# A change to a kernel

A Trainium2 kernel in raw Bass. Each change is traced through the code before it is run; then its result is given, and at the end why.

## The inputs

The reference program's inputs, by name, type and shape:

~~~text
x: float32 [16, 128, 128]
ctx_1024: float32 [16, 128, 128]
g_xattn: float32 [4]
g_ffn: float32 [4]
L0_xattn_W_proj: float32 [128, 128]
L0_xattn_b_proj: float32 [128]
L0_ffn_Wg: float32 [128, 8]
L0_ffn_W1: float32 [8, 128, 256]
L0_ffn_W2: float32 [8, 128, 256]
L0_ffn_W3: float32 [8, 256, 128]
L1_xattn_gamma_x: float32 [128]
L1_xattn_beta_x: float32 [128]
L1_xattn_gamma_l: float32 [128]
L1_xattn_beta_l: float32 [128]
L1_xattn_Wq: float32 [128, 512]
L1_xattn_Wkv: float32 [128, 1024]
L1_xattn_Wo: float32 [512, 128]
L1_ffn_router_w: float32 [16, 128]
L1_ffn_router_bias: float32 [16]
L1_ffn_up_proj: float32 [16, 128, 64]
L1_ffn_gate_proj: float32 [16, 128, 64]
L1_ffn_down_proj: float32 [16, 64, 128]
L1_ffn_sh_gate: float32 [128, 128]
L1_ffn_sh_up: float32 [128, 128]
L1_ffn_sh_down: float32 [128, 128]
L2_xattn_W_q: float32 [128, 128]
L2_xattn_b_q: float32 [128]
L2_xattn_W_k: float32 [128, 128]
L2_xattn_b_k: float32 [128]
L2_xattn_W_v: float32 [128, 128]
L2_xattn_b_v: float32 [128]
L2_xattn_W_out: float32 [128, 128]
L2_xattn_b_out: float32 [128]
L2_ffn_W_r: float32 [128, 128]
L2_ffn_W_k: float32 [128, 128]
L2_ffn_W_v: float32 [128, 128]
L2_ffn_mu_r: float32 [128]
L2_ffn_mu_k: float32 [128]
L3_xattn_Wq: float32 [128, 128]
L3_xattn_bq: float32 [128]
L3_xattn_Wk: float32 [128, 128]
L3_xattn_bk: float32 [128]
L3_xattn_Wv: float32 [128, 128]
L3_xattn_bv: float32 [128]
L3_xattn_Wo: float32 [128, 128]
L3_xattn_bo: float32 [128]
L3_ffn_Wr: float32 [8, 128]
L3_ffn_W1: float32 [8, 512, 128]
L3_ffn_b1: float32 [8, 512]
L3_ffn_W2: float32 [8, 128, 512]
L3_ffn_b2: float32 [8, 128]
~~~

## The kernel

This version passes the check below. Parts that the changes do not touch are left out, as marked.

~~~python
import concourse.bass as bass
from concourse import mybir
from contextlib import ExitStack
import numpy as np
FP32 = mybir.dt.float32
BF16 = mybir.dt.bfloat16
FP32R = mybir.dt.float32r
U32 = mybir.dt.uint32
I32 = mybir.dt.int32
ALU = mybir.AluOpType
ACT = mybir.ActivationFunctionType
AX = mybir.AxisListType
B, T, D = 16, 128, 128
# ... lines 14 to 19 left out
INNER = L1H * L1D
# ... lines 21 to 26 left out
SHARE = B * T
REGIONS = (E0 + 1, E1 + 1)
# ... lines 29 to 47 left out
    at, out = 0, {}
# ... lines 49 to 52 left out
def split(ap, b):
    return ap.rearrange("p (a b) -> p a b", b=b)
# ... lines 55 to 57 left out
def at(tile, b):
    if isinstance(b, int):
        return tile[:, b, :]
    return tile[:, bass.ds(b, 1), :].rearrange("p o n -> p (o n)")
def wait(eng, sem, value):
    if not isinstance(value, int) or value > 0:
        eng.wait_ge(sem, value)
# ... lines 65 to 68 left out
def walk(eng, stages):
    lags = [lag for _, lag in stages]
    for t in range(min(lags), max(lags) + B):
        for stage, lag in stages:
            if 0 <= t - lag < B:
                stage(t - lag, (t - lag) % 2)
# ... lines 75 to 82 left out
        self.nc, self.core, self.held, self.following, self.cleared = nc, core, [], [], False
    def new(self, prefix, text, following=False):
        made = [self.nc.alloc_semaphore(f"{prefix}_{name}") for name in text.split()]
        if following:
            self.following += made
        else:
            self.held += made
        return made
# ... lines 91 to 100 left out
        self.cleared = True
# ... lines 102 to 105 left out
def set_up(nc, ctx, k, a):
    def sb(name, shape, dt=FP32):
        return ctx.enter_context(nc.sbuf_tensor(name, shape, dt))
    k.x = sb("x_tok", [T, B, D])
    k.ctx = sb("ctx_tok", [T, B, D])
    k.ctxT = sb("ctx_feat", [D, B, T])
    k.xT = sb("xhat_feat", [D, B, T])
    k.rows_t = sb("rows", [128, width(ROWS)])
    k.rows = views(k.rows_t, ROWS)
    k.cols_t = sb("cols", [128, width(COLS)])
    k.cols = views(k.cols_t, COLS)
# ... lines 117 to 145 left out
    k.omu = sb("one_minus_mu", [128, 2])
# ... lines 147 to 152 left out
    k.to = sb("block_to", [T, RING], U32)
    k.small = sb("small", [128, 256])
    k.bank = ctx.enter_context(nc.psum_tensor("banks", [128, 8, 512], FP32))
def scratch(nc, ctx, k):
    k.e, k.pT, k.work, k.mid = (ctx.enter_context(nc.sbuf_tensor(name, shape, FP32)) for name, shape in (
# ... lines 158 to 172 left out
    t.past = p[0:n_experts, 0:t.blocks]
    t.over_limit = p[0:n_experts, 64:64 + SHARE // T]
    t.need, t.coef = p[0:n_experts, 96:97], p[0:n_experts, 97:98]
    t.mix = split(p[:, 128:128 + 3 * B], B)
# ... lines 177 to 276 left out
def load_block(nc, sems, k, a, ld):
    s = Semaphores()
    (s.zeroed, s.tanh, s.transposed, s.ctxT, s.ready, s.empty, s.order) = sems.new("load", """
        zeroed tanh transposed ctxT ready empty order""")
    c, rows = k.c, k.rows
    with nc.Block() as block:
# ... lines 283 to 303 left out
        def _(pe):
            pe.wait_ge(ld.consts, 16)
            pe.wait_ge(ld.rows, 32)
            for b in range(B):
                if b % 4 == 0:
                    pe.wait_ge(ld.ctx[b // 4], 16)
                last = nc.tensor.transpose(k.bank[:, b // 4, (b % 4) * T:(b % 4 + 1) * T], k.ctx[:, b, :], c["ident"])
# ... lines 311 to 346 left out
def small_head_attention(nc, sems, k, tag, src, masked, project, w_out, tg, tgb, w_gate, n_gate, ld, a, following=None):
# ... lines 348 to 350 left out
     s.ctxs, s.qkv, s.max, s.recip, s.biased, s.padded, s.kept) = sems.new(tag, """
        q keys shifted scores ots added logits_out xs2 otr exp pT ptr o oTp xh2 xT2 xh kT v xTp vpad pv
        oT out logits xhT ctxs qkv max recip biased padded kept""")
    c, cols = k.c, k.cols
    bank = k.bank
    MA, MB, PT = 6, 7, 4
    w = k.work
    qT = split(w[:, 0:256], T)
    kx = w[:, 1024:2048].rearrange("p (s j t) -> p s j t", s=2, j=HG)
    vpad = w[:, 2048:3072].rearrange("p (s h c) -> p s h c", s=2, h=NH)
    xh = split(w[:, 3072:3328], D)
    xhT = split(w[:, 3328:3584], T)
    kT = split(w[:, 3584:3840], T)
    ctxs = split(w[:, 3840:4096], T)
# ... lines 365 to 375 left out
    if w_gate is not None:
        routing_names(sems, tag, s)
        choose, place, rank, begin, count, mark, send = routing_steps(nc, k, s, ld, n_gate, 0)
# ... lines 379 to 384 left out
    with nc.Block() as block:
        @block.sync
        def _(sp):
            sems.clear_last(sp)
            if not project:
                half = SHARE // 128 * LINE // 2
                for part, region in enumerate([k.regions[0]] * REGIONS[0] + [k.regions[1]] * REGIONS[1]):
# ... lines 392 to 396 left out
                    from_ = (part if part <= E0 else part - REGIONS[0]) * SHARE
# ... lines 398 to 412 left out
        def _(pe):
            def scores(first):
                def stage(b, sl):
# ... lines 416 to 421 left out
                    for g in range(first, first + 2):
                        rows_ = slice(32 * g, 32 * g + 32)
                        last = nc.tensor.matmul(bank[:, g, :], qT[rows_, sl, :],
# ... lines 425 to 428 left out
            def output_transpose(b, sl):
# ... lines 430 to 434 left out
                for g in range(NG):
                    last = nc.tensor.transpose(bank[:, MB, g * 128:(g + 1) * 128], ots[:, g * 128:(g + 1) * 128],
                                               c["ident"])
                last.then_inc(s.otr, 1)
            def probs(first):
                def stage(b, sl):
                    wait(pe, s.exp, b + 1)
                    for g in range(first, first + 2):
# ... lines 443 to 445 left out
                        for j in range(HG):
                            h = g * HG + j
                            last = nc.tensor.transpose(bank[:, PT + g % 2, j * T:(j + 1) * T],
# ... lines 449 to 464 left out
            def in_T(b, sl):
# ... lines 466 to 473 left out
            def pv(b, sl):
                wait(pe, s.pT, b * NG + NG)
                wait(pe, s.vpad, b + 1)
                for g in range(NG):
                    for j in range(HG):
                        h = g * HG + j
                        last = nc.tensor.matmul(bank[32 * j:32 * j + 32, PT, g * T:(g + 1) * T], vpad[:, sl, h, :],
# ... lines 481 to 489 left out
            def qkv(b, sl):
# ... lines 491 to 504 left out
        def _(dve):
# ... lines 506 to 535 left out
            def stats_in(b, sl):
# ... lines 537 to 541 left out
            def norm_in(b, sl):
# ... lines 543 to 554 left out
            def values(b, sl):
# ... lines 556 to 566 left out
        def _(pool):
            pool.wait_ge(s.padded, 2)
            def dev_in(b, sl):
# ... lines 570 to 608 left out
        def _(act):
# ... lines 610 to 626 left out
            def in_T(b, sl):
# ... lines 628 to 656 left out
def latent_attention(nc, sems, k, ld, following):
# ... lines 658 to 660 left out
     s.logits, s.inv, s.max, s.nmax, s.xh, s.kept) = sems.new("a1", """
        ch lh v inT q k_ctx k_lat exp scores k1 kvT k2 t1 k3 t2 q1 v1 norm pT oT ptr pv added logits_out
        out xh2 xs2 xT2 logits inv max nmax xh kept""")
    c, cols, bank, w = k.c, k.cols, k.bank, k.work
    MA, MB, PT = 6, 7, 4
    qT = w[:, 0:1024].rearrange("p (s h t) -> p s h t", s=2, h=L1P)
    kT = w[:, 2048:4096].rearrange("p (s h t) -> p s h t", s=2, h=L1P)
# ... lines 668 to 672 left out
    ch, xh, lh, xh2, xs2 = (split(m[:, n * 256:(n + 1) * 256], 128) for n in range(5))
# ... lines 674 to 679 left out
    choose, place, rank, begin, count, mark, send = routing_steps(nc, k, s, ld, E1, 1)
# ... lines 681 to 689 left out
    with nc.Block() as block:
# ... lines 691 to 695 left out
        def _(pe):
            def in_T(b, sl):
# ... lines 698 to 702 left out
            def scores(half):
                def stage(b, sl):
# ... lines 705 to 708 left out
                    for p in range(2 * half, 2 * half + 2):
                        for par in range(2):
                            rows_ = slice(64 * par, 64 * par + 64)
                            last = nc.tensor.matmul(bank[:, 2 * half + par, (p % 2) * 256:(p % 2) * 256 + 256],
# ... lines 713 to 715 left out
            def project(weight, part, done, gate):
                def stage(b, sl):
                    gate(b)
                    for p in range(L1P):
                        last = nc.tensor.matmul(bank[:, MA, p * T:(p + 1) * T], k.w[weight][:, p * 128:(p + 1) * 128],
# ... lines 721 to 727 left out
            def values(i):
# ... lines 729 to 733 left out
            def probs(g0):
                def stage(b, sl):
                    for g in range(g0, g0 + 2):
# ... lines 737 to 740 left out
                        for j in range(4):
                            n = g * 4 + j
                            last = nc.tensor.transpose(bank[:, PT + g % 2, j * T:(j + 1) * T],
# ... lines 744 to 746 left out
            def pv(b, sl):
                wait(pe, s.pT, b * 4 + 4)
                wait(pe, s.v, 2 * b + 2)
                for p in range(L1P):
                    for i in range(2):
                        for par in range(2):
                            h = 2 * p + par
                            n = 4 * (p // 2) + 2 * par + p % 2
                            last = nc.tensor.matmul(bank[64 * par:64 * par + 64, PT, p * T:(p + 1) * T],
# ... lines 756 to 758 left out
            def out(b, sl):
# ... lines 760 to 763 left out
                for p in range(L1P):
                    last = nc.tensor.matmul(bank[:, MB, 0:D], oT[:, p * 128:(p + 1) * 128],
# ... lines 766 to 796 left out
        def _(dve):
            def normalise(b, sl):
# ... lines 799 to 801 left out
                for h in range(L1H):
                    part = k.e[:, sl, h * 256:(h + 1) * 256]
# ... lines 804 to 820 left out
            def values(b, sl):
# ... lines 822 to 829 left out
            def stats_in(b, sl):
# ... lines 831 to 833 left out
            def norm_in(b, sl):
# ... lines 835 to 862 left out
        def _(pool):
            def dev_in(b, sl):
# ... lines 865 to 891 left out
        def _(act):
            def in_T(b, sl):
                wait(act, s.inT, b + 1)
                wait(act, s.v1, 2 * (b - 1))
                for i, (gamma, beta) in enumerate((("gamma_x", "beta_x"), ("gamma_l", "beta_l"))):
                    last = nc.scalar.activation(kvT[:, sl, i * T:(i + 1) * T], bank[:, MA, i * T:(i + 1) * T], ACT.Identity,
                                                scale=cols[gamma], bias=cols[beta])
# ... lines 899 to 934 left out
            def values(b, sl):
# ... lines 936 to 941 left out
def expert_layer(nc, sems, k, tag, a, ld, layer, n, hidden, gated, ups, downs, gate, loaded, routed, table_bank):
    shared = layer == 1
    biased = not gated
# ... lines 945 to 947 left out
    (s.sums, s.steps, s.share, s.share_exp, s.xT, s.xT_out, s.up, s.hidT, s.y, s.y_out) = sems.new(tag, """
        sums steps share share_exp xT xT_out up hidT y y_out""", True)
# ... lines 950 to 956 left out
        s.sg, s.su, s.sgate, s.sh, s.sy, s.sadd, s.padded = sems.new(tag, "sg su sgate sh sy sadd padded", True)
    if layer == 2:
        (s.b2, s.to, s.scaled, s.summed) = sems.new(tag, "b2 to scaled summed", True)
# ... lines 960 to 962 left out
    bank, nb = k.bank, tile.blocks
# ... lines 964 to 975 left out
    xT = k.xT[:, :, :].rearrange("p b t -> p (b t)")
    count_at, end_at = bank[0:n, table_bank, 0:1], bank[0:n, table_bank, 1:2]
    line_at, expert_at = bank[0:1, table_bank, 64:64 + nb], bank[0:1, table_bank, 128:128 + nb]
    scaled = bank[:, :, 0:2 * D].rearrange("p q (j d) -> p q j d", j=2)
    why = "the table holds row numbers and offsets bounded by the number of experts"
    def registers(kind, ap, top):
        _, values = nc.values_load_multi_w_load_instructions(ap, engines=(kind,), min_val=0, max_val=top,
# ... lines 983 to 987 left out
    def sync(sp):
# ... lines 989 to 994 left out
        def load(m):
            if m > 0 and m % 8 == 0:
                c8 = min(8, nb - m)
                rows_.extend(registers(mybir.EngineType.SP, row_i[:, m:m + c8], REGIONS[layer % 2] * SHARE - T))
            if m >= RING:
                sp.wait_ge(s.xT, m - RING + 1)
                if not linear:
                    sp.wait_ge(s.to, m - RING + 1)
            sp.dma_start(tile.got[:, m % RING, :], region[bass.ds(rows_[m], T), :]).then_inc(got[m % RING], 16)
# ... lines 1004 to 1022 left out
    def shared_down(pe, q):
# ... lines 1024 to 1026 left out
        for i in range(4):
            last = nc.tensor.matmul(bank[:, 5 + q % 2, i * D:(i + 1) * D], tile.hidT[:, q % 2, i * T:(i + 1) * T],
# ... lines 1029 to 1049 left out
    def shared_add(dve, q):
        dve.wait_ge(s.sy, q + 1)
        xs = k.x[:, 4 * q:4 * q + 4, :].rearrange("p b d -> p (b d)")
        nc.vector.scalar_tensor_tensor(xs, bank[:, 5 + q % 2, :], gate, xs, ALU.mult, ALU.add).then_inc(s.sadd, 1)
    def shared_gated(dve, q):
# ... lines 1055 to 1058 left out
        nc.vector.tensor_tensor(tile.hidT[:, q % 2, :], tile.gate[:, q % 2, :], bank[:, 2 + q % 2, :],
                                ALU.mult).then_inc(s.sh, 1)
    def tensor(pe):
        pe.wait_ge(routed.pick, B)
        pe.wait_ge(routed.counted, B - 1)
        picks = [k.hist[:, 0, 0:n], k.hist[:, 1, 0:n]] + [k.pick[:, (B - 1) % 2, j, 0:n] for j in range(2)]
        for i, part in enumerate(picks):
            last = nc.tensor.matmul(count_at, part, k.ones[:, 0, 0:1], start=i == 0, stop=i == 3)
        last.then_inc(s.sums, 1)
# ... lines 1068 to 1074 left out
        nc.tensor.matmul(line_at, tile.coef, tile.past, start=True, stop=True)
        nc.tensor.matmul(expert_at, k.upto[0:n, E1 - 1:E1], tile.past, start=True, stop=True).then_inc(s.sums, 1)
# ... lines 1077 to 1090 left out
        def turn(m):
# ... lines 1092 to 1094 left out
            nc.tensor.transpose(bank[:, m % 2, 0:T], tile.got[:, m % RING, 0:D], k.c["ident"]).then_inc(s.xT, 1)
        def up(m):
# ... lines 1097 to 1100 left out
            if by_feature:
# ... lines 1102 to 1104 left out
                for i in range(4):
                    last = nc.tensor.matmul(bank[:, 2 + m % 4, i * T:(i + 1) * T],
                                            tile.weights[:, m % COPIES, i * 128:(i + 1) * 128], tile.gotT[:, m % 2, :],
                                            start=True, stop=True)
                last.then_inc(s.up, 1)
# ... lines 1110 to 1114 left out
        def hidden_T(m):
# ... lines 1116 to 1120 left out
            for i in range(chunks):
                last = nc.tensor.transpose(bank[:, 4 + m % 2, i * T:(i + 1) * T],
                                           tile.hid[:, m % 2, i * 128:(i + 1) * 128], k.c["ident"])
            last.then_inc(s.hT, 1)
        def down(m):
# ... lines 1126 to 1128 left out
            for i in range(chunks):
                last = nc.tensor.matmul(bank[:, 6 + m % 2, 0:D], tile.hidT[:, m % hidden_ring, i * T:(i + 1) * T],
                                        downs[:, bass.ds(offs[m] + (down_at + i * D), D)],
                                        start=i == 0, stop=i == chunks - 1)
            last.then_inc(s.y, 1)
# ... lines 1134 to 1146 left out
    def copy_weights(engine, kind, copy, offs, unit):
        engine.wait_ge(loaded[0], loaded[1])
        def step(m):
# ... lines 1150 to 1155 left out
            copy(tile.weights[:, m % COPIES, :], ups[:, bass.ds(offs[m] * unit, 512)]).then_inc(s.copied, 1)
        return step
    def exp_gap(act):
        act.wait_ge(s.share, SHARE_GAP)
        nc.scalar.activation(tile.mix[:, 1, :], tile.mix[:, 0, :], ACT.Exp).then_inc(s.share_exp, 1)
    def scalar(act):
# ... lines 1162 to 1166 left out
        def turned(m):
            act.wait_ge(s.xT, m + 1)
            if m > 1:
                act.wait_ge(s.up, m - 1)
            nc.scalar.activation(tile.gotT[:, m % 2, :], bank[:, m % 2, 0:T], ACT.Copy).then_inc(s.xT_out, 1)
# ... lines 1172 to 1179 left out
        def hidden_T(m):
# ... lines 1181 to 1185 left out
            if gated:
                nc.scalar.activation(tile.hidT[:, m % 2, 0:chunks * T], bank[:, 4 + m % 2, 0:chunks * T],
                                     ACT.Copy).then_inc(s.hidT, 1)
# ... lines 1189 to 1192 left out
            for i in range(chunks):
                last = nc.scalar.activation(tile.hidT[:, m % 3, i * T:(i + 1) * T], bank[:, 2 + m % 4, i * T:(i + 1) * T],
                                            ACT.Gelu, bias=k.cols["b1"][:, bass.ds(offs[m] + i, 1)])
            last.then_inc(s.hidT, 1)
        offs = []
        if biased:
            act.wait_ge(s.steps, OWN)
        if layer == 0:
            copied = copy_weights(act, mybir.EngineType.Activation,
                                  lambda to, from_: nc.scalar.activation(to, from_, ACT.Copy), [], 1)
# ... lines 1203 to 1205 left out
        for t in range(-1, nb + 2):
            if 0 <= t + 1 < nb:
                turned(t + 1)
            if gated and 0 <= t < nb:
# ... lines 1210 to 1212 left out
            if by_feature and not gated and 0 <= t < nb:
# ... lines 1214 to 1218 left out
        else:
            act.wait_ge(s.share, SHARE_ALL)
            for q in range(B // 2):
                act.wait_ge(both[q], 16)
                for j in range(2):
                    nc.scalar.activation(scaled[:, q, j, :], tile.both[:, 2 * q + 1, j, :], ACT.Copy,
                                         scale=k.shares[:, j, 2 * q + 1:2 * q + 2]).then_inc(s.scaled, 1)
    def vector(dve):
# ... lines 1227 to 1235 left out
        v.tensor_scalar(tile.coef, tile.need, -float(T), float(SHARE), ALU.mult, ALU.add).then_inc(s.steps, 1)
# ... lines 1237 to 1239 left out
        v.tensor_tensor(tile.past, k.numbers[0:n, 0, 0:nb], end_at.broadcast_to([n, nb]), ALU.is_ge).then_inc(s.steps, 1)
        dve.wait_ge(s.sums, TABLE)
        v.tensor_tensor(k.rows_i[0:1, 0:nb], line_at, k.numbers[0:1, 1, 0:nb], ALU.add).then_inc(s.steps, 1)
        v.tensor_scalar(k.offs_i[0:1, 0, 0:nb], expert_at, float(n - 1), float(up_step), ALU.min, ALU.mult).then_inc(s.steps, 1)
        if biased:
            v.tensor_scalar(k.offs_i[0:1, 1, 0:nb], expert_at, float(n - 1), float(PER), ALU.min,
                            ALU.mult).then_inc(s.steps, 1)
# ... lines 1247 to 1255 left out
        gap, ex, den = (tile.mix[:, i, :] for i in range(3))
        part = lambda j: k.top8[:, :, j:j + 1].rearrange("p b o -> p (b o)")
        shared_step = [0]
        def share(instruction):
            shared_step[0] += 1
            instruction.then_inc(s.share, 1)
            dve.wait_ge(s.share, shared_step[0])
        share(v.tensor_tensor(gap, part(1), part(0), ALU.subtract))
        share(v.tensor_scalar(gap, gap, -100.0, None, ALU.max))
        assert shared_step[0] == SHARE_GAP
        def shares():
            dve.wait_ge(s.share_exp, 1)
            share(v.tensor_scalar(den, ex, 1.0, None, ALU.add))
            share(v.reciprocal(den, den))
            share(v.tensor_scalar(k.shares[:, 0, :], den, gate, None, ALU.mult))
            share(v.tensor_tensor(k.shares[:, 1, :], ex, k.shares[:, 0, :], ALU.mult))
# ... lines 1272 to 1275 left out
        if biased:
            dve.wait_ge(s.b2, 16)
        def hidden_out(m):
            if by_feature:
# ... lines 1280 to 1282 left out
                v.tensor_tensor(tile.hidT[:, m % hidden_ring, 0:hidden], tile.gate[:, m % 2, 0:hidden],
                                bank[:, 2 + m % 4, hidden:2 * hidden], ALU.mult).then_inc(s.hidT, 1)
# ... lines 1285 to 1288 left out
            v.tensor_tensor(tile.hid[:, m % 2, 0:hidden], tile.gate[:, m % 2, 0:hidden],
                            bank[:, 2 + m % 2, hidden:2 * hidden], ALU.mult).then_inc(s.hid, 1)
        def destination(m):
# ... lines 1292 to 1294 left out
            v.tensor_scalar(k.to[:, m % RING:m % RING + 1], tile.got[:, m % RING, D:D + 1], float(TAGS - RING * T),
                            k.mine[:, m % RING:m % RING + 1], ALU.subtract, ALU.max).then_inc(s.to, 1)
        def result(m):
# ... lines 1298 to 1303 left out
            if not biased:
                v.tensor_copy(tile.y[:, m % RING, :], bank[:, 6 + m % 2, 0:D]).then_inc(s.y_out, 1)
                return
            v.tensor_tensor(tile.y[:, m % RING, :], bank[:, 6 + m % 2, 0:D], tile.b2[:, bass.ds(offs[m] * (D // PER), D)],
# ... lines 1308 to 1312 left out
        for t in range(nb + 2):
            if layer == 2 and t + COPIES - 1 < nb:
                copied(t + COPIES - 1)
            if t < nb:
                if gated:
# ... lines 1318 to 1324 left out
        else:
            for q in range(B // 2):
                own, other = k.x[:, 2 * q, :], k.x[:, 2 * q + 1, :]
                dve.wait_ge(both[q], 16)
                for j in range(2):
                    if j:
                        dve.wait_ge(s.summed, 4 * q + 1)
                    v.scalar_tensor_tensor(own, tile.both[:, 2 * q, j, :], k.shares[:, j, 2 * q:2 * q + 1], own,
                                           ALU.mult, ALU.add).then_inc(s.summed, 1)
                    dve.wait_ge(s.scaled, 2 * q + 2)
                    if j:
                        dve.wait_ge(s.summed, 4 * q + 2)
                    v.tensor_tensor(other, scaled[:, q, j, :], other, ALU.add).then_inc(s.summed, 1)
    def gpsimd(pool):
        if linear:
# ... lines 1340 to 1342 left out
            if shared:
                pool.wait_ge(s.sg, 4)
            sems.clear_own(pool)
        for m in range(0 if linear else nb):
            pool.wait_ge(s.to, m + 1)
            pool.wait_ge(s.y_out, m + 1)
            nc.gpsimd.indirect_dma_start(k.results, bass.IndirectOffsetOnAxis(k.to[:, m % RING:m % RING + 1], 0),
                                         tile.y[:, m % RING, :], None).then_inc(put[m % RING], 16)
    programs = Core()
    programs.sync, programs.tensor, programs.scalar, programs.vector, programs.gpsimd = sync, tensor, scalar, vector, gpsimd
    programs.shared_gate, programs.shared_up = shared_gate, shared_up
# ... lines 1354 to 1365 stand in the diff
    with nc.Block() as block:
        @block.sync
        def _(sp):
            sems.clear_last(sp)
        @block.tensor
        def _(pe):
            def in_T(b, sl):
                wait(pe, s.xh, b + 1)
# ... lines 1374 to 1397 stand in the diff
                wait(act, s.tt, b - 1)
# ... lines 1399 to 1405 stand in the diff
            pool.wait_ge(s.cleared, 1)
            def dev_in(b, sl):
                dev(pool, sl, b + 1)
            def square(b, sl):
# ... lines 1410 to 1416 stand in the diff
                stats(dve, at(k.x, b), sl, b + 1, s.xh)
# ... lines 1418 to 1436 stand in the diff
                wait(dve, s.added, b - 1)
                nc.vector.tensor_tensor(tt[:, sl, :], bank[:, 4 + sl, 0:D], sg[:, sl, :], ALU.mult).then_inc(s.tt, 1)
            def add(b, sl):
                wait(dve, s.tt, b + 1)
# ... lines 1441 to 1460 stand in the diff
    top8, ngt, mxv, rs, ri = (r[:, 1536 + 8 * n:1544 + 8 * n] for n in range(5))
    eqT, cwT = w[:, 6144:6144 + B], w[:, 6160:6160 + B]
    sn = norm_names(sems, "c3_in")
    stats, dev, norm = layer_norm_steps(nc, k, sn, *norm_scratch(k.small, 0))
    with nc.Block() as block:
        @block.tensor
        def _(pe):
            def in_T(b, sl):
                wait(pe, s.xh, b + 1)
                wait(pe, s.xhT, b - 1)
# ... lines 1471 to 1492 stand in the diff
            nc.tensor.transpose(bank[:, 7, 128:128 + B], eq, c["ident"][0:B, 0:B]).then_inc(s.eqT, 1)
            pe.wait_ge(s.eqT_out, 1)
            nc.tensor.matmul(bank[0:B, 7, 256:256 + T], eqT, c["earlier"], start=True, stop=True).then_inc(s.rank, 1)
            pe.wait_ge(s.cw, 1)
            nc.tensor.transpose(bank[:, 6, 128:128 + B], cw, c["ident"][0:B, 0:B]).then_inc(s.cwT, 1)
            pe.wait_ge(s.cwT_out, 1)
            nc.tensor.matmul(bank[0:B, 6, 256:256 + T], cwT, c["mirror"], start=True, stop=True).then_inc(s.cr, 1)
        @block.scalar
        def _(act):
            def in_T(b, sl):
                wait(act, s.xT, b + 1)
                wait(act, s.qkv, b - 1)
                nc.scalar.activation(xhT[:, sl, :], bank[:, sl, 0:T], ACT.Copy).then_inc(s.xhT, 1)
            def qk(b, sl):
                wait(act, s.qkv, b + 1)
                wait(act, s.g, b - 1)
                nc.scalar.activation(qT[:, sl, :], bank[:, 2 + sl, 0:T], ACT.Identity, bias=cols["b3q"])
                nc.scalar.activation(kT[:, sl, :], bank[:, 2 + sl, T:2 * T], ACT.Identity, bias=cols["b3k"]).then_inc(s.qk_out, 1)
            walk(act, [(qk, 2), (in_T, 0)])
            act.wait_ge(s.pen, 2)
            nc.scalar.activation(ex, tmp, ACT.Exp, accum_out=rs[:, 0:1]).then_inc(s.ex, 1)
        @block.gpsimd
        def _(pool):
            def dev_in(b, sl):
# ... lines 1517 to 1522 stand in the diff
            sems.clear_last(sp)
            def send(b, sl):
# ... lines 1525 to 1540 stand in the diff
                stats(dve, at(k.x, b), sl, b + 1, s.xh)
# ... lines 1542 to 1550 stand in the diff
                nc.vector.tensor_tensor(at(vtok, b), bank[:, 2 + sl, 256:384], k.rows["b3v"], ALU.add).then_inc(s.v, 1)
            def twice(b, sl):
# ... lines 1553 to 1566 stand in the diff
            step(v.max(top8, gm))
            fifth = top8[:, TOP_SHIFTS - 1:TOP_SHIFTS]
            v.tensor_scalar(eq, gm, fifth, None, ALU.is_equal).then_inc(s.eq, 1)
            step(v.tensor_scalar(gt, gm, fifth, None, ALU.is_gt))
            step(v.tensor_reduce(ngt[:, 0:1], gt, AX.X, ALU.add))
            dve.wait_ge(s.eqT, 1)
            v.tensor_copy(eqT, bank[:, 7, 128:128 + B]).then_inc(s.eqT_out, 1)
            dve.wait_ge(s.rank, 1)
            step(v.tensor_scalar(sel, bank[0:B, 7, 256:256 + T], ngt[:, 0:1], float(TOP_SHIFTS), ALU.add, ALU.is_lt))
            step(v.tensor_tensor(sel, sel, eq, ALU.mult))
            step(v.tensor_tensor(sel, sel, gt, ALU.add))
            step(v.tensor_scalar(pen, sel, -MASKED, MASKED, ALU.mult, ALU.add))
            dve.wait_ge(s.m, 1)
            step(v.tensor_tensor(tmp, m, pen, ALU.add))
            v.tensor_reduce(mxv[:, 0:1], tmp, AX.X, ALU.max).then_inc(s.pen, 1)
            dve.wait_ge(s.pen, 1)
            v.tensor_scalar(tmp, tmp, mxv[:, 0:1], None, ALU.subtract).then_inc(s.pen, 1)
            dve.wait_ge(s.ex, 1)
            step(v.reciprocal(ri[:, 0:1], rs[:, 0:1]))
            v.tensor_scalar(cw, ex, ri[:, 0:1], None, ALU.mult).then_inc(s.cw, 1)
            dve.wait_ge(s.cwT, 1)
# ... lines 1588 to 1597 stand in the diff
    vs, agg, xh2, xs2 = (split(w[:, 256 * n:256 * (n + 1)], 128) for n in range(4))
    so = norm_names(sems, "r3_out")
    routing_names(sems, "r3", s)
    choose, place, rank, begin, count, mark, send = routing_steps(nc, k, s, ld, E3, 2)
    then = following(s)
    st, mv, rstd = split(k.small[:, 0:24], 6), split(k.small[:, 24:32], 2), split(k.small[:, 32:40], 2)
    stats, dev, norm = layer_norm_steps(nc, k, so, st, mv, rstd)
    tg = k.tg[:, 3:4]
# ... lines 1606 to 1611 stand in the diff
        def _(pool):
            def sent(b, sl):
                send(pool, b)
            def deviations(b, sl):
                if b % 2 == 0:
                    two = slice(b % 4, b % 4 + 2)
                    wait(pool, so.var_eps, b + 2)
                    wait(pool, s.xh2, b - 2)
                    nc.gpsimd.tensor_tensor(rstd[:, two, 1:2], rstd[:, two, 0:1],
                                            k.half[:, 0:1].unsqueeze(1).broadcast_to([T, 2, 1]), ALU.pow).then_inc(so.rstd, 2)
            begin(pool)
            walk(pool, [(deviations, 0), (sent, 2)])
            then.gpsimd(pool)
        @block.tensor
        def _(pe):
            def mirror(b, sl):
                wait(pe, s.vs, b)
                nc.tensor.matmul(bank[:, 7, 0:D], c["mirror"], at(vtok, b), start=True, stop=True).then_inc(s.vm, 1)
# ... lines 1630 to 1635 stand in the diff
                wait(pe, s.added, b - 1)
                nc.tensor.matmul(bank[:, 2 + sl, 0:D], agg[:, sl, :], k.w["wo3"], start=True, stop=True).then_inc(s.out, 1)
            def next_T(b, sl):
                wait(pe, s.xh2, b + 1)
                wait(pe, s.xs2, b - 1)
                wait(pe, s.picked, b - 2)
                nc.tensor.transpose(bank[:, 4 + sl, 0:T], k.line[:, b % LINES, 0, 0:D], c["ident"]).then_inc(s.xT2, 1)
            def ranks(b, sl):
                wait(pe, s.xs2, min(b + 2, B))
                rank(pe, b, bank[:, 5 - sl, 256:256 + E3])
# ... lines 1646 to 1649 left out
            walk(pe, [(ranks, 6), (aggregate, 1), (logits, 5), (mirror, 0), (out, 1), (next_T, 4)])
            then.tensor(pe)
        @block.scalar
        def _(act):
            def mirrored(b, sl):
                wait(act, s.vm, b + 1)
                wait(act, s.agg, b - 1)
                nc.scalar.activation(vs[:, sl, :], bank[:, 7, 0:D], ACT.Copy).then_inc(s.vs, 1)
            def aggregated(b, sl):
                wait(act, s.agg, b + 1)
                wait(act, s.out, b - 1)
                nc.scalar.activation(agg[:, sl, :], bank[:, sl, 0:T], ACT.Copy).then_inc(s.agg_out, 1)
            def next_T(b, sl):
                wait(act, s.xT2, b + 1)
                wait(act, s.logits, b - 1)
                nc.scalar.activation(xs2[:, sl, :], bank[:, 4 + sl, 0:T], ACT.Copy).then_inc(s.xs2, 1)
            def logits(b, sl):
                wait_apart(act, k, s.logits, b + 1)
                nc.scalar.activation(at(k.logits, b)[:, 0:E3], bank[:, 6, 0:E3], ACT.Copy).then_inc(s.logits_out, 1)
            def marked(b, sl):
                wait(act, s.marked, 3)
                wait(act, ld.sent[b % LINES], lines_sent(2, b))
                nc.scalar.activation(k.line[:, b % LINES, :, D:D + 1], k.marks[:, b, :].unsqueeze(2),
                                     ACT.Copy).then_inc(s.tagged, 1)
            walk(act, [(logits, 5), (mirrored, 0), (next_T, 4), (marked, 4), (aggregated, 0)])
            then.scalar(act)
        @block.vector
        def _(dve):
            def add(b, sl):
                wait(dve, s.out, b + 1)
                nc.vector.scalar_tensor_tensor(at(k.x, b), bank[:, 2 + sl, 0:D], tg, at(k.x, b), ALU.mult,
                                               ALU.add).then_inc(s.added, 1)
            def stats_out(b, sl):
                wait(dve, s.added, b + 1)
                stats(dve, at(k.x, b), b % 4, b + 1, so.var_eps)
# ... lines 1685 to 1703 left out
            walk(dve, [(spread_out, 1), (add, 0), (placed, 4), (counted, 4), (stats_out, 0), (norm_out, 2),
                       (chosen, 3)])
            then.vector(dve)
def flamingo_layers(nc, a, out, until=8):
    ctx = ExitStack()
    with ctx:
# ... lines 1710 to 1712 left out
        scratch_g = nc.dram_tensor("shifted_rows", [B, T, 2 * T], FP32, kind="Internal").ap()
        scratch_c = nc.dram_tensor("circulant_rows", [B, 2 * T], FP32, kind="Internal").ap()
        ld = Semaphores()
        ld.consts, ld.rows, ld.out = (ctx.enter_context(nc.semaphore(f"dma_{name}")) for name in ("consts", "rows", "out"))
        ld.ctx = [ctx.enter_context(nc.semaphore(f"dma_ctx_{n}")) for n in range(4)]
        ld.x = [ctx.enter_context(nc.semaphore(f"dma_x_{n}")) for n in range(4)]
        k.passed = ctx.enter_context(nc.semaphore("passed"))
        ld.weights = [ctx.enter_context(nc.semaphore(f"dma_{name}")) for name, _ in a.weight_parts]
        w = k.w
        ld.sent = [ctx.enter_context(nc.semaphore(f"dma_lines_{n}")) for n in range(LINES)]
        ld.put = [ctx.enter_context(nc.semaphore(f"dma_results_{n}")) for n in range(RING)]
        ld.got = [ctx.enter_context(nc.semaphore(f"dma_blocks_{n}")) for n in range(RING)]
        ld.stored = [ctx.enter_context(nc.semaphore(f"dma_sorted_{n}")) for n in range(RING)]
        ld.late = [ctx.enter_context(nc.semaphore(f"dma_late_{n}")) for n in range(2)]
        ld.empty = [ctx.enter_context(nc.semaphore(f"dma_empty_{n}")) for n in range(2)]
# ... lines 1728 to 1734 left out
        with Sublayer(nc, k) as sems:
            small_head_attention(nc, sems, k, "a0", None, True, False, w["w_proj"], k.tg[:, 0:1], k.tgb[:, 0, :],
                                 w["wg0"], E0, ld, a, lambda routed: expert_layer(
                                     nc, sems, k, "f0", a, ld, 0, E0, H0, True, k.experts0.rearrange("p e n -> p (e n)"),
                                     None, k.tg[:, 4:5], (ld.weights[1], 48), routed, 4))
        with Sublayer(nc, k) as sems:
            latent_attention(nc, sems, k, ld, lambda routed: expert_layer(
                nc, sems, k, "f1", a, ld, 1, E1, H1, True, k.experts1[:, :, :].rearrange("p e n -> p (e n)"),
                None, k.tg[:, 5:6], (ld.weights[3], 80), routed, 4))
        with Sublayer(nc, k) as sems:
            small_head_attention(nc, sems, k, "a2", None, False, True, w["wo2"], k.tg[:, 2:3], k.tgb[:, 1, :],
                                 None, 0, ld, a)
        with Sublayer(nc, k) as sems:
            receptance_layer(nc, sems, k)
# ... lines 1749 to 1755 stand in the diff
            @block.sync
            def _(sp):
                for sem in k.used:
                    sp.sem_clear(sem)
                sp.wait_ge(ld.out, 128)
                for n, count in ((0, 16), (1, 48), (2, 16), (3, 80), (4, 16), (5, 16)):
                    sp.wait_ge(ld.weights[n], count)
# ... lines 1763 to 1767 left out
def shape_constants():
# ... lines 1769 to 1775 left out
    column = np.zeros((128, 2 * B - 1))
    column[:, B - 1] = 1.0 / 128
    consts = [np.eye(128), cos, sin, (p % 32) // DH == np.arange(HG)[None, :], p < t, (p + t) % 128 == 0, column,
# ... lines 1779 to 1782 left out
def kernel(**inputs):
# ... lines 1784 to 1789 left out
    wk, wv = wkv[:, :INNER], wkv[:, INNER:]
# ... lines 1791 to 1793 left out
    weights = [
        [i["L0_xattn_W_proj"].T, i["L0_ffn_Wg"]],
        [stack(i["L0_ffn_W1"]), stack(i["L0_ffn_W2"]), w3],
        [i["L1_xattn_Wq"], wk, wk[:, rotated], wv, tall(i["L1_xattn_Wo"]), i["L1_ffn_router_w"].T],
# ... lines 1798 to 1804 left out
    cols = [i[n].reshape(128, 1) for n in ("L1_xattn_gamma_x", "L1_xattn_beta_x", "L1_xattn_gamma_l", "L1_xattn_beta_l",
                                           "L2_xattn_b_q", "L2_xattn_b_k", "L2_ffn_mu_r", "L2_ffn_mu_k", "L3_xattn_bq",
                                           "L3_xattn_bk")]
    cols.append(i["L3_ffn_b1"].reshape(E3 * M3 // 128, 128).T)
# ... lines 1809 to 1811 left out
    arrays = {"x": i["x"], "ctx": i["ctx_1024"], "rows": np.concatenate(rows), "cols": cat(COLS, cols), "consts": consts,
# ... lines 1813 to 1821 left out
    a.x, a.ctx, a.rows, a.cols, a.consts, a.down, a.b2_3 = (
        dram[name] for name in ("x", "ctx", "rows", "cols", "consts", "down", "b2_3"))
# ... lines 1824 to 1828 left out
~~~

## The check

Each version is built for the chip and then run in the instruction-level simulator with its race detector on. The run must end, and the outputs must be finite and agree with the reference within bounds. A version can fail by a data race, a semaphore race, a deadlock, NaN or inf, wrong values, a read of memory that it has not written, or a refusal by the build. The simulator fills memory that was never written with NaN and refuses most reads of bytes that still belong to an earlier tile.

## Change 1, to the kernel above

~~~diff
--- before.py
+++ after.py
@@ -1354,12 +1354,13 @@
     return programs
 def receptance_layer(nc, sems, k):
     s = Semaphores()
-    (s.xh, s.xs, s.xT, s.xr, s.xk, s.kr, s.rk, s.ka, s.tt, s.kv, s.cleared, s.pk, s.sg, s.pr, s.added) = sems.new("f2", """
-        xh xs xT xr xk kr rk ka tt kv cleared pk sg pr added""")
+    (s.xh, s.xs, s.xT, s.kr, s.rk, s.ka, s.tt, s.kv, s.cleared, s.sg, s.added, s.scaled) = sems.new("f2", """
+        xh xs xT kr rk ka tt kv cleared sg added scaled""")
     c, cols, bank, w = k.c, k.cols, k.bank, k.work
     xh = split(w[:, 0:256], D)
     xs = w[:, 256:256 + 2 * 130].rearrange("p (s t) -> p s t", s=2)
-    pr, pk, xr, xk, sg, kr, ka, tt = (split(w[:, 1024 + 256 * n:1280 + 256 * n], T) for n in range(8))
+    sg, kr, ka, tt = (split(w[:, 1024 + 256 * n:1280 + 256 * n], T) for n in range(4))
+    wr_now, wr_past, wk_now, wk_past = (k.mid[:, D * n:D * n + D] for n in range(4))
     sn = norm_names(sems, "f2_in")
     stats, dev, norm = layer_norm_steps(nc, k, sn, *norm_scratch(k.small, 0))
     tg = k.tg[:, 6:7]
@@ -1374,24 +1375,28 @@
                 wait(pe, s.xs, b - 1)
                 nc.tensor.transpose(bank[:, sl, 0:T], xh[:, sl, :], c["ident"]).then_inc(s.xT, 1)
             def project(b, sl):
-                wait(pe, s.xr, b + 1)
-                wait(pe, s.xk, b + 1)
+                wait(pe, s.scaled, 4)
+                wait(pe, s.xs, b + 1)
                 wait(pe, s.kr, b - 1)
-                nc.tensor.matmul(bank[:, 2 + sl, 0:D], xr[:, sl, :], k.w["wr"], start=True, stop=True)
-                nc.tensor.matmul(bank[:, 2 + sl, D:2 * D], k.w["wk"], xk[:, sl, :], start=True, stop=True).then_inc(s.rk, 1)
+                now, past = xs[:, sl, 1:T + 1], xs[:, sl, 0:T]
+                nc.tensor.matmul(bank[:, 2 + sl, 0:D], now, wr_now, start=True, stop=False)
+                nc.tensor.matmul(bank[:, 2 + sl, 0:D], past, wr_past, start=False, stop=True)
+                nc.tensor.matmul(bank[:, 2 + sl, D:2 * D], wk_now, now, start=True, stop=False)
+                nc.tensor.matmul(bank[:, 2 + sl, D:2 * D], wk_past, past, start=False, stop=True).then_inc(s.rk, 1)
             def value(b, sl):
                 wait(pe, s.ka, b + 1)
                 wait(pe, s.tt, b - 1)
                 nc.tensor.matmul(bank[:, 4 + sl, 0:D], ka[:, sl, :], k.w["wv"], start=True, stop=True).then_inc(s.kv, 1)
-            walk(pe, [(value, 4), (in_T, 0), (project, 2)])
+            walk(pe, [(value, 2), (in_T, 0), (project, 1)])
         @block.scalar
         def _(act):
+            for to, weight, share in ((wr_now, "wr", cols["mu_r"]), (wr_past, "wr", k.omu[:, 0:1]),
+                                      (wk_now, "wk", cols["mu_k"]), (wk_past, "wk", k.omu[:, 1:2])):
+                nc.scalar.activation(to, k.w[weight], ACT.Copy, scale=share).then_inc(s.scaled, 1)
             act.wait_ge(s.cleared, 1)
             def in_T(b, sl):
                 wait(act, s.xT, b + 1)
-                wait(act, s.xr, b - 1)
-                wait(act, s.xk, b - 1)
-                wait(act, s.pk, b - 1)
+                wait(act, s.rk, b - 1)
                 nc.scalar.activation(xs[:, sl, 1:T + 1], bank[:, sl, 0:T], ACT.Copy).then_inc(s.xs, 1)
             def gates(b, sl):
                 wait(act, s.rk, b + 1)
@@ -1399,7 +1404,7 @@
                 wait(act, s.ka, b - 1)
                 nc.scalar.activation(sg[:, sl, :], bank[:, 2 + sl, 0:D], ACT.Sigmoid).then_inc(s.sg, 1)
                 nc.scalar.activation(kr[:, sl, :], bank[:, 2 + sl, D:2 * D], ACT.Relu).then_inc(s.kr, 1)
-            walk(act, [(gates, 3), (in_T, 0)])
+            walk(act, [(in_T, 0), (gates, 1)])
         @block.gpsimd
         def _(pool):
             nc.gpsimd.memset(xs, 0.0).then_inc(s.cleared, 1)
@@ -1410,7 +1415,7 @@
                 wait(pool, s.kr, b + 1)
                 wait(pool, s.kv, b - 1)
                 nc.gpsimd.tensor_tensor(ka[:, sl, :], kr[:, sl, :], kr[:, sl, :], ALU.mult).then_inc(s.ka, 1)
-            walk(pool, [(dev_in, 0), (square, 4)])
+            walk(pool, [(dev_in, 0), (square, 2)])
         @block.vector
         def _(dve):
             def stats_in(b, sl):
@@ -1418,19 +1423,6 @@
             def norm_in(b, sl):
                 wait(dve, s.xT, b - 1)
                 norm(dve, xh[:, sl, :], at(k.x, b), sl, b + 1).then_inc(s.xh, 1)
-            def previous(b, sl):
-                wait(dve, s.xs, b + 1)
-                wait(dve, s.xk, b - 1)
-                nc.vector.tensor_scalar(pr[:, sl, :], xs[:, sl, 0:T], k.omu[:, 0:1], None, ALU.mult).then_inc(s.pr, 1)
-                nc.vector.tensor_scalar(pk[:, sl, :], xs[:, sl, 0:T], k.omu[:, 1:2], None, ALU.mult).then_inc(s.pk, 1)
-            def mix(b, sl):
-                wait(dve, s.rk, b - 1)
-                wait(dve, s.pr, b + 1)
-                nc.vector.scalar_tensor_tensor(xr[:, sl, :], xs[:, sl, 1:T + 1], cols["mu_r"], pr[:, sl, :], ALU.mult,
-                                               ALU.add).then_inc(s.xr, 1)
-                wait(dve, s.pk, b + 1)
-                nc.vector.scalar_tensor_tensor(xk[:, sl, :], xs[:, sl, 1:T + 1], cols["mu_k"], pk[:, sl, :], ALU.mult,
-                                               ALU.add).then_inc(s.xk, 1)
             def gated(b, sl):
                 wait(dve, s.kv, b + 1)
                 wait(dve, s.sg, b + 1)
@@ -1441,20 +1433,20 @@
                 wait(dve, s.xh, b + 1)
                 nc.vector.scalar_tensor_tensor(at(k.x, b), tt[:, sl, :], tg, at(k.x, b), ALU.mult,
                                                ALU.add).then_inc(s.added, 1)
-            walk(dve, [(stats_in, 0), (norm_in, 1), (mix, 3), (previous, 2), (add, 6), (gated, 5)])
+            walk(dve, [(stats_in, 0), (add, 4), (norm_in, 1), (gated, 4)])
 def correlation_block(nc, sems, k, scratch_g, scratch_c):
     s = Semaphores()
-    (s.xh, s.xhT, s.xT, s.ctxs, s.qk_out, s.v, s.qkv, s.g2, s.g, s.skew, s.mean, s.m, s.all_mean, s.eq,
+    (s.xh, s.xhT, s.xT, s.qk_out, s.v, s.qkv, s.g2, s.g, s.mean, s.m, s.all_mean, s.eq,
      s.eqT, s.eqT_out, s.rank, s.cw, s.cwT, s.cwT_out, s.cr, s.pen, s.ex, s.biased, s.sent0, s.sent1,
-     s.cr2, s.sent_c, s.circ, s.step) = sems.new("c3", """
-        xh xhT xT ctxs qk_out v qkv g2 g skew mean m all_mean eq eqT eqT_out rank cw cwT cwT_out cr pen
-        ex biased sent0 sent1 cr2 sent_c circ step""")
+     s.cr2, s.sent_c, s.step) = sems.new("c3", """
+        xh xhT xT qk_out v qkv g2 g mean m all_mean eq eqT eqT_out rank cw cwT cwT_out cr pen
+        ex biased sent0 sent1 cr2 sent_c step""")
+    skewed = sems.new("c3", "skew0 skew1 skew2 skew3")
     c, cols, bank, w = k.c, k.cols, k.bank, k.work
-    xh, xhT, qT, kT, ctxs = (split(w[:, 256 * n:256 * (n + 1)], 128) for n in range(5))
+    xh, xhT, qT, kT = (split(w[:, 256 * n:256 * (n + 1)], 128) for n in range(4))
     g2 = w[:, 1280:1792].rearrange("p (s r t) -> p s r t", s=2, r=2)
     vtok = w[:, 2048:4096].rearrange("p (b d) -> p b d", b=B)
     skew = k.e[:, 0, :].rearrange("p (b t) -> p b t", b=B)
-    circ = k.pT[:, :].rearrange("p (b t) -> p b t", b=B)
     r = w[0:B, 4096:8192]
     m, gm, gt, eq, sel, pen, ex, cw, tmp = (r[:, 128 * n:128 * (n + 1)] for n in range(9))
     cr2 = split(r[:, 1280:1536], T)
@@ -1471,22 +1463,20 @@
                 nc.tensor.transpose(bank[:, sl, 0:T], xh[:, sl, :], c["ident"]).then_inc(s.xT, 1)
             def project(b, sl):
                 wait(pe, s.xhT, b + 1)
-                wait(pe, s.ctxs, b + 1)
                 wait(pe, s.qk_out, b - 1)
                 wait(pe, s.v, b - 1)
                 nc.tensor.matmul(bank[:, 2 + sl, 0:T], k.w["wq3"], xhT[:, sl, :], start=True, stop=True)
-                nc.tensor.matmul(bank[:, 2 + sl, T:2 * T], k.w["wk3"], ctxs[:, sl, :], start=True, stop=True)
-                nc.tensor.matmul(bank[:, 2 + sl, 256:384], ctxs[:, sl, :], k.w["wv3"], start=True, stop=True).then_inc(s.qkv, 1)
+                nc.tensor.matmul(bank[:, 2 + sl, T:2 * T], k.w["wk3"], at(k.ctxT, b), start=True, stop=True)
+                nc.tensor.matmul(bank[:, 2 + sl, 256:384], at(k.ctxT, b), k.w["wv3"], start=True, stop=True).then_inc(s.qkv, 1)
             def products(b, sl):
                 wait(pe, s.qk_out, b + 1)
                 wait(pe, s.g2, b - 1)
                 nc.tensor.matmul(bank[:, 4 + sl, 0:T], kT[:, sl, :], qT[:, sl, :], start=True, stop=True).then_inc(s.g, 1)
-            walk(pe, [(in_T, 0), (products, 3), (project, 1)])
-            pe.wait_ge(s.skew, 16)
-            for b in range(B):
-                last = nc.tensor.matmul(bank[0:B, 6, 0:T], c["column"][:, B - 1 - b:2 * B - 1 - b], skew[:, b, :],
-                                        start=b == 0, stop=b == B - 1)
-            last.then_inc(s.mean, 1)
+            def means(b, sl):
+                pe.wait_ge(skewed[b % 4], 16 * (b // 4) + 16)
+                nc.tensor.matmul(bank[0:B, 6, 0:T], c["column"][:, B - 1 - b:2 * B - 1 - b], skew[:, b, :],
+                                 start=b == 0, stop=b == B - 1).then_inc(s.mean, 1)
+            walk(pe, [(in_T, 0), (products, 3), (project, 1), (means, 8)])
             pe.wait_ge(s.m, 1)
             nc.tensor.matmul(bank[0:B, 7, 0:T], c["mean"][0:B, :], m, start=True, stop=True).then_inc(s.all_mean, 1)
             pe.wait_ge(s.eq, 1)
@@ -1517,6 +1507,7 @@
                 dev(pool, sl, b + 1)
             walk(pool, [(dev_in, 0)])
             pool.wait_ge(s.xh, B)
+            pool.wait_ge(s.cr2, 1)
             nc.gpsimd.tensor_tensor(k.x[:, :, :], k.x[:, :, :], over(k.tgb[:, 2, :], B, 1), ALU.add).then_inc(s.biased, 1)
         @block.sync
         def _(sp):
@@ -1525,16 +1516,17 @@
                 wait(sp, s.g2, b + 1)
                 dst = scratch_g[b] if isinstance(b, int) else scratch_g[bass.ds(b, 1)].rearrange("o t n -> (o t) n")
                 sp.dma_start(dst, g2[:, sl, :, :].rearrange("p r t -> p (r t)")).then_inc((s.sent0, s.sent1)[sl], 16)
-            walk(sp, [(send, 0)])
-            sp.wait_ge((s.sent0, s.sent1)[0], 16 * B // 2)
-            sp.wait_ge((s.sent0, s.sent1)[1], 16 * B // 2)
             row = 2 * T
-            sp.dma_start(skew, bass.AP(scratch_g.tensor, 0, [[row + 1, T], [T * row, B], [1, T]])).then_inc(s.skew, 16)
+            def load(b, sl):
+                sp.wait_ge((s.sent0, s.sent1)[sl], 8 * (b - sl) + 16)
+                if b >= 4:
+                    sp.wait_ge(skewed[b % 4], 16 * (b // 4))
+                sp.dma_start(skew[:, b, :], bass.AP(scratch_g.tensor, b * T * row,
+                                                    [[row + 1, T], [1, T]])).then_inc(skewed[b % 4], 16)
+            walk(sp, [(send, 0), (load, 1)])
             sp.wait_ge(s.cr2, 1)
             sp.dma_start(scratch_c, cr2.rearrange("p r t -> p (r t)")).then_inc(s.sent_c, 16)
             sp.wait_ge(s.sent_c, 16)
-            sp.dma_start(circ, bass.AP(scratch_c.tensor, 0, [[1, T], [row, B], [1, T]])).then_inc(s.circ, 16)
-            sp.wait_ge(s.circ, 16)
         @block.vector
         def _(dve):
             def stats_in(b, sl):
@@ -1542,9 +1534,6 @@
             def norm_in(b, sl):
                 wait(dve, s.xT, b - 1)
                 norm(dve, xh[:, sl, :], at(k.x, b), sl, b + 1).then_inc(s.xh, 1)
-            def context(b, sl):
-                wait(dve, s.qkv, b - 1)
-                nc.vector.tensor_copy(ctxs[:, sl, :], at(k.ctxT, b)).then_inc(s.ctxs, 1)
             def values(b, sl):
                 wait(dve, s.qkv, b + 1)
                 wait(dve, s.qk_out, b + 1)
@@ -1553,14 +1542,14 @@
                 wait(dve, s.g, b + 1)
                 wait(dve, (s.sent0, s.sent1)[sl], 8 * (b - sl))
                 nc.vector.tensor_copy(g2[:, sl, :, :], over(bank[:, 4 + sl, 0:T], 2, 1)).then_inc(s.g2, 1)
-            walk(dve, [(stats_in, 0), (norm_in, 1), (values, 5), (twice, 6), (context, 2)])
+            walk(dve, [(stats_in, 0), (norm_in, 1), (values, 5), (twice, 6)])
             v = nc.vector
             done = [0]
             def step(instruction):
                 done[0] += 1
                 instruction.then_inc(s.step, 1)
                 dve.wait_ge(s.step, done[0])
-            dve.wait_ge(s.mean, 1)
+            dve.wait_ge(s.mean, B)
             v.tensor_copy(m, bank[0:B, 6, 0:T]).then_inc(s.m, 1)
             dve.wait_ge(s.all_mean, 1)
             step(v.tensor_copy(gm, bank[0:B, 7, 0:T]))
@@ -1588,10 +1577,12 @@
             v.tensor_copy(cwT, bank[:, 6, 128:128 + B]).then_inc(s.cwT_out, 1)
             dve.wait_ge(s.cr, 1)
             v.tensor_copy(cr2, over(bank[0:B, 6, 256:256 + T], 2, 1)).then_inc(s.cr2, 1)
-def roll_block(nc, sems, k, ld, following):
+PARTS = (0, 2, 6, 11, B)
+def roll_block(nc, sems, k, ld, scratch_c, following):
     s = Semaphores()
     (s.xs2, s.vs, s.vm, s.agg_out, s.agg, s.added, s.out, s.xh2, s.xT2, s.logits_out, s.logits) = sems.new("r3", """
         xs2 vs vm agg_out agg added out xh2 xT2 logits_out logits""")
+    s.circ = sems.new("r3", "circ0 circ1 circ2 circ3")
     c, bank, w = k.c, k.bank, k.work
     vtok = w[:, 2048:4096].rearrange("p (b d) -> p b d", b=B)
     circ = k.pT[:, :].rearrange("p (b t) -> p b t", b=B)
@@ -1606,6 +1597,10 @@
     with nc.Block(no_gpsimd_drain=True) as block:
         @block.sync
         def _(sp):
+            for part in range(4):
+                from_, to = PARTS[part:part + 2]
+                sp.dma_start(circ[:, from_:to, :], bass.AP(scratch_c.tensor, from_ * 2 * T,
+                                                           [[1, T], [2 * T, to - from_], [1, T]])).then_inc(s.circ[part], 16)
             sems.clear_last(sp)
             then.sync(sp)
         @block.gpsimd
@@ -1630,6 +1625,8 @@
             def aggregate(b, sl):
                 wait(pe, s.vs, b + 1)
                 wait(pe, s.agg_out, b - 1)
+                if b in PARTS:
+                    pe.wait_ge(s.circ[PARTS.index(b)], 16)
                 nc.tensor.matmul(bank[:, sl, 0:T], vs[:, sl, :], at(circ, b), start=True, stop=True).then_inc(s.agg, 1)
             def out(b, sl):
                 wait(pe, s.agg_out, b + 1)
@@ -1749,7 +1746,7 @@
         with Sublayer(nc, k) as sems:
             correlation_block(nc, sems, k, scratch_g, scratch_c)
         with Sublayer(nc, k) as sems:
-            roll_block(nc, sems, k, ld, lambda routed: expert_layer(
+            roll_block(nc, sems, k, ld, scratch_c, lambda routed: expert_layer(
                 nc, sems, k, "f3", a, ld, 2, E3, M3, False, w["w1_3"], w["w2_3"], k.tg[:, 7:8], (ld.weights[5], 16),
                 routed, 7))
         with nc.Block(no_gpsimd_drain=True) as block:
~~~

### Trace

1. The diff, hunk by hunk.
 - f2 names: `xr xk pk pr` go and `scaled` is added. Four `w` buffers go. `wr_now, wr_past, wk_now, wk_past` take `k.mid` columns 0 to 511.
 - PE `project`: four matmuls into bank 2+sl, gated by `s.scaled` 4 and `s.xs`. PE lags become value 2, in_T 0, project 1.
 - ACT: four weight scalings; `in_T` waits on `s.rk`; walk is in_T 0, gates 1.
 - Pool: square lag goes from 4 to 2.
 - DVE: `previous` and `mix` go; walk is stats_in 0, add 4, norm_in 1, gated 4.
 - c3: `ctxs` goes and PE reads `k.ctxT`; skew becomes 16 loads on four `skewed` semaphores; `means` joins the PE walk in bank 6; the circ load leaves; Pool waits on `s.cr2`.
 - r3: circ is loaded in four parts, with PE waits at `PARTS`; `scratch_c` is passed in.

2. Scaled weights: who writes, who reads? ACT writes each with `nc.scalar.activation(to, k.w[weight], ACT.Copy, scale=share).then_inc(s.scaled, 1)`. PE reads after `wait(pe, s.scaled, 4)`, which needs all four increments. The scale is a [128, 1] column per input feature, and the contraction in both products runs over that partition. The algebra holds: now·(mu W) + past·(omu W), where the old code mixed the inputs. An SBUF source and a per-partition scale are legal on ScalarE. Latent attention already splits 1280 columns out of what its `m` names, though that alias and the declared size of `k.mid` are in left-out lines.

3. Accumulation in bank 2+sl. The receptance group starts at columns 0:D and finishes with its second matmul. Only then does the key group set `start=True`, clearing bits over the whole bank. The Trainium skill's PSUM page says that such a clear leaves data alone, and the first group has no matmul left to add. The partial sums survive.

4. `xs` reuse. Pool zeroes both slots and ACT waits on `s.cleared`, so column 0 is zero for past. ACT `in_T(2)` waits `s.rk >= 1`, which is project(0), the last reader of slot 0. `in_T(15)` waits for 14, which is project(13). PE `project(b)` waits `s.xs >= b+1`. The removed waits on xr, xk and pk named readers that no longer exist. No uncovered access appears here.

5. Do the shortened lags still order each engine's own program? `walk` runs t upward and, for each t, the stages in list order:
 `for stage, lag in stages: if 0 <= t - lag < B: stage(t - lag, (t - lag) % 2)`.
 PE at t=2: value(0), in_T(2), project(1). value(0) needs ka 1, from Pool square(0) at its t=2. That needs kr 1, from ACT gates(0) at its t=1, which needs rk 1 from project(0) at PE t=1. All of that is issued earlier, so the PE, ACT and Pool chain for item 0 moves.

6. DVE with list (stats_in 0), (add 4), (norm_in 1), (gated 4). Trips by hand:
 - t=0: stats_in(0).
 - t=1: stats_in(1), norm_in(0).
 - t=2: stats_in(2), norm_in(1).
 - t=3: stats_in(3), norm_in(2).
 - t=4: stats_in(4), add(0), norm_in(3), gated(0).
 
 norm_in(2) waits `s.xT >= 1` and norm_in(3) would wait for 2; both are ordinary. The suspicion is add(0): can its wait be met before gated(0)?

7. `def add(b, sl): wait(dve, s.tt, b + 1)`. For b=0 the value is 1, and `wait` emits `eng.wait_ge(sem, value)` since 1 > 0. The only printed increment of `s.tt` is in gated: `nc.vector.tensor_tensor(tt[:, sl, :], bank[:, 4 + sl, 0:D], sg[:, sl, :], ALU.mult).then_inc(s.tt, 1)`. `gated(0)` is called on the same engine, in the same trip t=4, two stages after add(0). In the old list add had lag 6 and gated lag 5, so gated(0) came at t=5 and add(0) at t=6. Now both have lag 4 and add stands first. The wait on `s.tt >= 1` sits ahead of the instruction that would raise it, in one instruction stream.

8. Could another path raise `s.tt`? The other printed uses of it are waits: PE value (`s.tt, b - 1`) and ACT gates (`s.tt, b - 1`). The semaphore is allocated afresh under "f2" by `sems.new`, and nothing printed leaves a starting value in it. The four omitted lines of `Sublayer` bookkeeping concern clears, which cannot raise a count. Could DVE skip the wait? Each engine has its own program counter and runs its stream in order; the Trainium skill's architecture page gives semaphores as the only synchronisation, and its PSUM page gives VectorE's queue as strict FIFO. DVE stops at add(0).

9. What the others do then. norm_in(3) never issues, so PE blocks in in_T(3) on `s.xh >= 4`. ACT then lacks xT 4, and Pool soon lacks deviations or kr. No engine waits for anything that could free DVE. The stop needs no particular timing.

10. c3, briefly. Sync per trip: send(t), load(t-1). load(0) waits sent0 16, load(2) waits 32 and load(15) waits sent1 8·14+16=128; each slot sent eight times gives 128. load(4) waits `skewed[0] >= 16`, after load(0). PE means(b) waits `16*(b//4)+16`, with lag 8 after products at 3, and g2 needs only products. Bank 6 takes one group over 16 matmuls, and no other bank-6 write occurs before `s.mean` reaches B. Suspicion over `ctxT`: it was filled in an earlier block and read by DVE here before, so PE reading it adds no writer. These lines close.

11. r3. Sync waited `s.sent_c` 16 at the end of c3, so `scratch_c` has landed. Parts 0:2, 2:6, 6:11 and 11:16 cover B, and PE waits at b = 0, 2, 6, 11 on the matching semaphore. The reads are covered, though this code is not reached.

12. Weighing. The certain fault is in receptance_layer, which runs before c3 and r3: DVE waits for `s.tt >= 1` in add(0) with its only increment queued behind it. No race or illegal operand appeared before that point on the printed lines, so the forecast is a hang at the first trip with both stages, t=4.

Verdict before the run: it deadlocks (chance of passing: 3 in 100).

### Result

The version deadlocked.

~~~text
DeadlockException: Deadlock detected!
simulate(): machine quiescent with 5 timeline(s) still parked — deadlock:
  Core 0: DVE waits for an instruction of its own.
  Core 0: DVE is stuck at I-15209 (EventSemaphore, just before kernel.py:1434): f2_tt (Sem247) is 0 and must be >= 1. DVE I-15216 (TensorTensor, kernel.py:1430) would add 1, but comes 5 instructions after this wait, on the same engine; 15 more instructions would add to it.
  Core 0: ACT is stuck at I-14959 (EventSemaphore, just before kernel.py:1400): f2_xT (Sem243) is 3 and must be >= 4. PE I-14761 (Matmult, kernel.py:1376) would add 1, but comes 1 instruction after I-14760, where PE is stuck; 12 more instructions would add to it.
  Core 0: SP is stuck at I-15413 (EventSemaphore, just before kernel.py:99): barrier_Pool_Activation_PE_DVE_SP_release (Sem97) is 0 and must be >= 1. PL I-15416 (EventSemaphore, just before kernel.py:186) would add 4, but comes 53 instructions after I-15096, where PL is stuck; 3 more instructions would add to it.
  Core 0: PE is stuck at I-14760 (EventSemaphore, just before kernel.py:1376): f2_xh (Sem241) is 3 and must be >= 4. DVE I-15213 (TensorScalarPtr, kernel.py:191) would add 1, but comes 3 instructions after I-15209, where DVE is stuck; 12 more instructions would add to it.
  Core 0: PL is stuck at I-15096 (EventSemaphore, just before kernel.py:1417): f2_kr (Sem244) is 2 and must be >= 3. ACT I-14965 (Activation, kernel.py:1406) would add 1, but comes 4 instructions after I-14959, where ACT is stuck; 13 more instructions would add to it.
~~~

## Trying a fix

Step 7 found this fault: DVE's I-15209 waits for `f2_tt` >= 1 in `add(0)`, and I-15216 in `gated(0)` comes 5 instructions later. A repair must put `gated(b)` ahead of `add(b)`; lag 3 restores the old one-trip lead and keeps `add` at 4.

~~~diff
--- before.py
+++ after.py
@@ -1434,5 +1434,5 @@
                 nc.vector.scalar_tensor_tensor(at(k.x, b), tt[:, sl, :], tg, at(k.x, b), ALU.mult,
                                                ALU.add).then_inc(s.added, 1)
-            walk(dve, [(stats_in, 0), (add, 4), (norm_in, 1), (gated, 4)])
+            walk(dve, [(stats_in, 0), (add, 4), (norm_in, 1), (gated, 3)])
 def correlation_block(nc, sems, k, scratch_g, scratch_c):
     s = Semaphores()
~~~

`gated(b)` now runs in trip b+3 and `add(b)` in b+4. The new risk is a cycle through the earlier `gated`: at t=3 it needs value(0), hence square(0), gates(0) and project(0), which need DVE work only up to stats_in(2) and norm_in(1), already issued. `tt` reuse holds, since gated(b) waits for `s.added` >= b-1, which add(b-2) raises, and add(b-2) precedes gated(b), so that wait can be met. The c3 and r3 changes have not yet run and carry the remaining risk. Chance of passing: 90 in 100.

The patched version passed the check.

The run confirms that `gated` at lag 3 beside `add` at lag 4 lets the receptance layer finish, and that the c3 and r3 hunks pass together with it in the simulator; none was tested alone, and the patched version was not run on a chip. The patch cures the fault and adds no wait. It gives up only the lag of 4 that the change chose for `gated`; the rest of the change stays. No printed line shows another place to mend.

## Why change 1 failed

The rule comes from the code's own order: `walk` emits the stages of a trip in list order into one DVE stream, so a wait whose first increment stands later in that stream is never met. The Trainium skill's PSUM page calls the VectorE queue strict FIFO, so a chip would hang too (not run). Before the change, `(add, 6), (gated, 5)` protected these lines: the larger lag of `add` outweighed its earlier place in the list.

The trace in hindsight. Steps 6 and 7 decided it, and step 9's chain agrees with the message.

One loose detail stands in step 8: "The four omitted lines of `Sublayer` bookkeeping". Four is the count of the last marker alone, lines 102 to 105; lines 75 to 82 and 91 to 100 around the same code are left out too, 22 lines in all. What they do cannot be checked on the page; the message's zero count for the semaphore settles the doubt.

Step 10 has a false one, "g2 needs only products": `twice` also waits on `wait(dve, (s.sent0, s.sent1)[sl], 8 * (b - sl))`, the sends of earlier items in that slot. Those sends stand earlier, so no cycle comes of it, and the patched version passed through that code. Step 2's doubt over the size of `k.mid` rested on left-out lines; the patched version was built and passed with that placement. No second fault showed.

To carry over. When lags or list order in a software-pipelined `walk` change, compare each stage that waits for its own item with the producer on the same engine. The producer needs the smaller lag or, with equal lags, the earlier place in the list; otherwise the first such wait stands ahead of the increment that it needs.
